# A change to a kernel

A Trainium2 kernel in raw Bass. Each change is traced through the code before it is run; then its result is given, and at the end why.

## The inputs

From the reference program:

~~~python
kernel_name = 'mk_rec_standalone_d1_rec_r8_13c186'
_drawn_inputs = setup_inputs
def setup_inputs(seed: int=0):
    np.random.seed(seed)
    _w = jnp.asarray
    def _rec_inputs():
        import jax
        import jax.numpy as jnp
        _rk = jax.random.key(seed)
        r_x = jax.random.randint(jax.random.fold_in(_rk, 1), (512, 26, 8), 0, 125000, jnp.int32)
        return r_x
    r_x = _rec_inputs()
    def _L0_rec_setup():
        import jax, jax.numpy as jnp
        import numpy as np
        V = 125000
        D = 64
        F = 26
        L = 8
        B = 512
        IN_DIM = F * D
        HIDDENS = (1024, 1024, 512)
        key = jax.random.key(seed)
        ks = jax.random.split(key, 4 + 4 * len(HIDDENS))
        inp = {}
        inp['x'] = jax.random.randint(ks[0], (B, F, L), 0, V, dtype=jnp.int64)
        inp['emb_table'] = jax.random.normal(ks[1], (V, D), dtype=jnp.float32) * 0.01
        ki = 2
        for i, h in enumerate(HIDDENS):
            inp[f'w1_{i}'] = jax.random.normal(ks[ki], (IN_DIM, h), dtype=jnp.float32) * 0.02
            inp[f'b1_{i}'] = jnp.zeros((h,), dtype=jnp.float32)
            inp[f'w2_{i}'] = jax.random.normal(ks[ki + 1], (h, IN_DIM), dtype=jnp.float32) * 0.02
            inp[f'b2_{i}'] = jnp.zeros((IN_DIM,), dtype=jnp.float32)
            ki += 2
        inp['lin_w'] = jax.random.normal(ks[ki], (IN_DIM, 1), dtype=jnp.float32) * 0.02
        inp['lin_b'] = jnp.zeros((1,), dtype=jnp.float32)
        return inp
    _L0_rec_all = _L0_rec_setup()
    _L0_rec_in = {k: v for k, v in _L0_rec_all.items() if k in ('emb_table', 'w1_0', 'b1_0', 'w2_0', 'b2_0', 'w1_1', 'b1_1', 'w2_1', 'b2_1', 'w1_2', 'b1_2', 'w2_2', 'b2_2', 'lin_w', 'lin_b')}
    del _L0_rec_all
    return {'r_x': r_x, 'L0_rec_emb_table': _L0_rec_in['emb_table'], 'L0_rec_w1_0': _L0_rec_in['w1_0'], 'L0_rec_b1_0': _L0_rec_in['b1_0'], 'L0_rec_w2_0': _L0_rec_in['w2_0'], 'L0_rec_b2_0': _L0_rec_in['b2_0'], 'L0_rec_w1_1': _L0_rec_in['w1_1'], 'L0_rec_b1_1': _L0_rec_in['b1_1'], 'L0_rec_w2_1': _L0_rec_in['w2_1'], 'L0_rec_b2_1': _L0_rec_in['b2_1'], 'L0_rec_w1_2': _L0_rec_in['w1_2'], 'L0_rec_b1_2': _L0_rec_in['b1_2'], 'L0_rec_w2_2': _L0_rec_in['w2_2'], 'L0_rec_b2_2': _L0_rec_in['b2_2'], 'L0_rec_lin_w': _L0_rec_in['lin_w'], 'L0_rec_lin_b': _L0_rec_in['lin_b']}
def setup_inputs(seed=0):
    import zlib
    import numpy as np
    out = dict(_drawn_inputs(seed))
    spreads = {'L0_rec_b1_0': (0.0, 0.8),
     'L0_rec_b2_0': (0.0, 0.429),
     'L0_rec_b1_1': (0.0, 0.8),
     'L0_rec_b2_1': (0.0, 0.8),
     'L0_rec_b1_2': (0.0, 2.0),
     'L0_rec_b2_2': (0.0, 2.0)}
    factors = {'L0_rec_emb_table': 8.0,
     'L0_rec_w1_0': 8.0,
     'L0_rec_w2_0': 8.0,
     'L0_rec_w1_1': 8.0,
     'L0_rec_w1_2': 6.874,
     'L0_rec_w2_2': 3.453}
    for name, (base, spread) in spreads.items():
        noise = np.random.default_rng([zlib.crc32(name.encode()), seed]).standard_normal(out[name].shape)
        drawn = base * np.exp(spread * noise) if base else spread * noise
        out[name] = jnp.asarray(drawn.astype(out[name].dtype))
    for name, factor in factors.items():
        out[name] = (out[name] * factor).astype(out[name].dtype)
    return out
~~~

## The kernel

This version passes the check below. Lines that stand in the diff are not repeated here, as marked.

~~~python
from contextlib import ExitStack
import concourse.bass as bass
from concourse import mybir
F32 = mybir.dt.float32
I32 = mybir.dt.int32
ALU = mybir.AluOpType
ACT = mybir.ActivationFunctionType
AX = mybir.AxisListType
P = 128
BATCH, FIELDS, LOOKUPS, DIM = 512, 26, 8, 64
IN_DIM = FIELDS * DIM
HIDDENS = (1024, 1024, 512)
LAYERS = len(HIDDENS)
FC = IN_DIM // P
FPC = P // DIM
HC = [h // P for h in HIDDENS]
QUADS = 4
# ... lines 18 to 34 stand in the diff
        self.first, self.width, self.base, self.chunks = first, width, base, chunks
class Tile:
# ... lines 37 to 47 stand in the diff
        quads = QUADS // self.side
        if quads > 1:
            return [Block(s * QUAD, QUAD, s * QCHUNKS, QCHUNKS) for s in range(quads)]
        return [Block(0, 2 * P, 0, 2), Block(2 * P, QUAD - 2 * P, 2, 1)]
    def rests(self):
        quads = QUADS // self.side
        return [(j, s * QUAD + QCHUNKS * P) for j in range(self.side) for s in range(quads)]
    def order(self, blocks, chunks):
        share = chunks // self.side
        return [(j * share + block.base + i, u) for u, block in enumerate(blocks)
                for j in range(self.side) for i in range(block.chunks)]
    def h_order(self, n):
        return self.order(self.h_blocks(n), HC[n])
# ... lines 61 to 91 stand in the diff
        self.columns = ALL[t].columns
        self.after = 0
def lay_out_chunks():
    chunks, held, at = [], [0] * RING, 0
    index = 0
    for tile in ALL:
        if tile.last:
            at = 0
        for k in range(FC):
            limit = LAST_RING if tile.last else RING
            if at + tile.columns > limit:
                at = 0
            chunk = Chunk(tile.t, k, at, index)
            chunk.after = max(held[at:at + tile.columns])
            for c in range(at, at + tile.columns):
                held[c] = len(chunks) + 1
# ... lines 108 to 151 stand in the diff
        def sem(name):
            return ctx.enter_context(nc.semaphore(name))
# ... lines 154 to 171 stand in the diff
            area = slot - SLOTS
            if area < RING // AREA:
                return rows[:, area * AREA * DIM:area * AREA * DIM + width]
            at = area - RING // AREA
            if at < 2:
                return w2[0][:, at, 0:width]
            at -= 2
            return w2[0][:, 2 + at // 3, at % 3 * 512:at % 3 * 512 + width]
# ... lines 180 to 193 stand in the diff
        bags_turned = sem("bags_turned")
        bags_copied = sem("bags_copied")
        bank_done = sem("bank_done")
        bank_copied = sem("bank_copied")
# ... lines 198 to 204 stand in the diff
        block = ctx.enter_context(nc.Block())
        @block.sync
        def _(sp):
            sp.dma_start(idx_all[:, 0:LOADED_FIRST], idx_d[:, 0:LOADED_FIRST]).then_inc(first_idx_in, 16)
# ... lines 209 to 230 stand in the diff
        @block.gpsimd
# ... lines 232 to 238 stand in the diff
                for g in range(chunk.columns):
                    nc.gpsimd.indirect_dma_start(
                        rows[:, (chunk.begin + g) * DIM:(chunk.begin + g + 1) * DIM], None, table_d,
                        bass.IndirectOffsetOnAxis(ap=idx_all[:, chunk.index + g:chunk.index + g + 1], axis=0),
                    ).then_inc(rows_in[at % LANDINGS], 16)
        @block.vector
        def _(dve):
            def add_rows(t, k):
                at = t * FC + k
                chunk = CHUNKS[at]
                dve.wait_ge(rows_in[at % LANDINGS], landed(at))
                if t and k == 0:
                    dve.wait_ge(bags_turned, bag_units_before(t))
                gathered = rows[:, chunk.begin * DIM:(chunk.begin + chunk.columns) * DIM]
                nc.vector.tensor_reduce(
# ... lines 254 to 333 stand in the diff
                nc.scalar.activation(y[:, 0:m], lin_ps[0:1, 0:m], ACT.Sigmoid,
                                     bias=lin_b[0:1, 0:1]).then_inc(y_ready, 1)
                if not tile.last:
                    act.wait_ge(y_ready, t + 1)
                    act.dma_start(out_d[:, FIRST_ROW[t]:FIRST_ROW[t] + m], y[:, 0:m]).then_inc(stored, 16)
# ... lines 339 to 464 stand in the diff
    import numpy as np
    import concourse.bacc as bacc
    from concourse.bass_utils import run_bass_kernel_spmd
    def given(name):
        return np.ascontiguousarray(inputs["L0_rec_" + name])
    x = np.asarray(inputs["r_x"])
    def by_partition(tile):
        part = x[FIRST_ROW[tile.t]:FIRST_ROW[tile.t] + tile.m]
        part = part.reshape(tile.m, FIELDS, tile.side, tile.lookups).transpose(2, 0, 1, 3)
        return part.reshape(P, FIELDS * tile.lookups)
    idx = np.ascontiguousarray(np.concatenate([by_partition(tile) for tile in ALL], axis=1))
    consts = np.zeros((P, CONSTS), np.float32)
    consts[:, IDENT:IDENT + P] = np.eye(P)
    consts[:, HALVES:HALVES + P // 2] = np.tile(np.eye(P // 2), (2, 1))
    consts[:, QUARTERS:QUARTERS + P // 4] = np.tile(np.eye(P // 4), (4, 1))
    def on_partitions(a):
        return a.reshape(-1, P).T
    params = np.ascontiguousarray(np.concatenate(
        [on_partitions(given(f"b1_{n}")) for n in range(3)] + [on_partitions(given(f"b2_{n}")) for n in range(3)]
        + [on_partitions(given("lin_w"))], axis=1))
    def quads(w):
        rows = w.shape[0]
# ... lines 487 to 493 stand in the diff
        arrays[f"w2_{n}"] = quads(given(f"w2_{n}"))
    nc = bacc.Bacc("TRN2", target_bir_lowering=False, num_devices=1)
# ... lines 496 to 502 stand in the diff
~~~

## The check

Each version is built for the chip and then run in the instruction-level simulator with its race detector on. The run must end, and the outputs must be finite and agree with the reference within bounds. A version can fail by a data race, a semaphore race, a deadlock, NaN or inf, wrong values, a read of memory that it has not written, or a refusal by the build. The simulator fills memory that was never written with NaN and refuses most reads of bytes that still belong to an earlier tile.

## Change 1, to the kernel above

~~~diff
--- before.py
+++ after.py
@@ -18,17 +18,18 @@
 QCHUNKS = FC // QUADS
 REST = P // QUADS
 QUAD = QCHUNKS * P + REST
-TILES = [128, 128, 128, 64, 32, 32]
+TILES = [32, 128, 128, 128, 64, 32]
 LAST = len(TILES) - 1
 FIRST_ROW = [sum(TILES[:t]) for t in range(len(TILES))]
-REDUCED_AFTER = [[1] * 6, [1] * 6, [2] * 6, [2] * 6, [1] * 6, [0] * 6]
-EARLY = [0] + [sum(r) for r in REDUCED_AFTER[:-1]]
-BAG_UNITS = [[4, 4, 4, 1]] * 5 + [[4, 4, 4, 1]]
-RING, LAST_RING = 80, 32
+ASIDE = {(128, 64): [1, 2, 2, 2, 2], (64, 32): [1, 2, 3, 2, 2]}
+REDUCED = {(32, 128): [0, 1, 1, 0], (128, 128): [0, 2, 2, 1], (128, 64): [1, 4, 4, 1], (64, 32): [1, 5, 4, 1]}
+REDUCED_IN = [REDUCED[pair] for pair in zip(TILES, TILES[1:])] + [[0] * 4]
+REDUCED_BEFORE = [0] + [sum(r) for r in REDUCED_IN[:-1]]
+BAG_UNITS = [4, 4, 4, 1]
+RING, LAST_RING = 64, 32
 AREA = 16
 LOADED_FIRST = 2 * FPC * LOOKUPS
-SLOTS = 6
-SLABS = LAYERS * FC
+SLOTS = 7
 HEAD = 2
 class Block:
     def __init__(self, first, width, base, chunks):
@@ -37,11 +38,16 @@
     def __init__(self, t):
         self.t, self.m = t, TILES[t]
         self.side = P // self.m
+        self.small = self.side > 1
         self.lookups = LOOKUPS // self.side
         self.columns = FPC * self.lookups
         self.last = t == LAST
+        self.aside = sum(ASIDE.get((TILES[t - 1], self.m), [])) if t else 0
+        self.bag_units = [1] * FC if self.small else BAG_UNITS
     def h_blocks(self, n):
         share = HIDDENS[n] // self.side
+        if self.small and n == 0:
+            return [Block(0, share, 0, share // P)]
         width = max(P, share // 2)
         return [Block(at, width, at // P, width // P) for at in range(0, share, width)]
     def f_blocks(self):
@@ -61,31 +67,54 @@
     def f_order(self):
         return self.order(self.f_blocks(), FC - 1) + [(FC - 1, len(self.f_blocks()))]
     def bag_order(self):
-        units = BAG_UNITS[self.t]
-        return list(enumerate(u for u, count in enumerate(units) for _ in range(count)))
-    def slabs(self):
-        return [(n, k) for n in range(LAYERS) for k, _ in (self.f_order() if n else self.bag_order())]
-    def h_bankwise(self, n):
-        return {1: 3, 2: 1, 4: 4}[self.side]
-    def f_bankwise(self, n):
-        return HC[n] // 2 if self.side == 4 else 4
+        return list(enumerate(u for u, count in enumerate(self.bag_units) for _ in range(count)))
+    def blocks_of(self, p):
+        return self.f_blocks() if p % 2 else self.h_blocks(p // 2)
+    def order_of(self, p):
+        if p % 2:
+            return self.h_order(p // 2)
+        return self.f_order() if p else self.bag_order()
+    def bankwise(self, p):
+        if p % 2:
+            return HC[p // 2] // 2 if self.side == 4 else 4
+        return {1: 3, 2: 1, 4: 4 if p else 1}[self.side]
+    def head(self, p):
+        return HEAD if p and len(self.blocks_of(p - 1)) > 1 else 0
+    def steps(self, p):
+        count, blocks = len(self.order_of(p)), len(self.blocks_of(p))
+        begin, head, whole = (0 if p else self.aside), self.head(p), count - self.bankwise(p)
+        return ([(at, 0) for at in range(begin, head)]
+                + [(at, s) for at in range(begin, whole) for s in range(1 if at < head else 0, blocks)]
+                + [(at, s) for s in range(blocks) for at in range(max(begin, whole), count) if s or at >= head])
+    def turns_at(self, p):
+        whole = len(self.order_of(p)) - self.bankwise(p)
+        return self.steps(p).index((whole + (self.bankwise(p) - 1) // 2, 1)) if len(self.blocks_of(p)) > 1 else None
+    def aside_at(self, p):
+        counts = [] if self.last or not ALL[self.t + 1].aside else ASIDE[self.m, TILES[self.t + 1]]
+        if not p or not counts or not counts[p - 1]:
+            return {}, {}
+        done, count = sum(counts[:p - 1]), counts[p - 1]
+        begin, end = self.head(p), len(self.steps(p)) - 2
+        if p % 2 == 0:
+            units = [u for _, u in self.order_of(p)]
+            begin = self.steps(p).index((units.index(1), 0))
+        if self.turns_at(p) is not None:
+            end = min(end, self.turns_at(p))
+        turned = {begin + (end - begin) * i // count: done + i for i in range(count)}
+        multiplied = {begin + (end - begin) * (2 * i + 1) // (2 * count) + 1: done + i for i in range(count)}
+        return turned, multiplied
 ALL = [Tile(t) for t in range(len(TILES))]
-def units_before(t, n=0, features=False):
-    at = 0
-    for tile in ALL[:t]:
-        at += sum(len(tile.h_blocks(i)) + len(tile.f_blocks()) + 1 for i in range(LAYERS))
-    tile = ALL[t]
-    at += sum(len(tile.h_blocks(i)) + len(tile.f_blocks()) + 1 for i in range(n))
-    return at + (len(tile.h_blocks(n)) if features else 0)
-def banks_before(t, n=0, features=False):
-    at = 0
-    for tile in ALL[:t]:
-        at += sum(len(tile.h_blocks(i)) + len(tile.f_blocks()) for i in range(LAYERS))
-    tile = ALL[t]
-    at += sum(len(tile.h_blocks(i)) + len(tile.f_blocks()) for i in range(n))
-    return at + (len(tile.h_blocks(n)) if features else 0)
+def units_before(t, p=0):
+    def of(tile, q):
+        return len(tile.blocks_of(q)) + q % 2
+    return sum(of(tile, q) for tile in ALL[:t] for q in range(2 * LAYERS)) + sum(of(ALL[t], q) for q in range(p))
+def features_before(t, n=0):
+    return sum(LAYERS * (len(tile.f_blocks()) + 1) for tile in ALL[:t]) + n * (len(ALL[t].f_blocks()) + 1)
+def banks_before(t, p=0):
+    return (sum(len(tile.blocks_of(q)) for tile in ALL[:t] for q in range(2 * LAYERS))
+            + sum(len(ALL[t].blocks_of(q)) for q in range(p)))
 def bag_units_before(t):
-    return sum(len(BAG_UNITS[i]) for i in range(t))
+    return sum(len(tile.bag_units) for tile in ALL[:t])
 class Chunk:
     def __init__(self, t, k, begin, index):
         self.t, self.k, self.begin, self.index = t, k, begin, index
@@ -108,44 +137,51 @@
             chunks.append(chunk)
             at += tile.columns
             index += tile.columns
-    return chunks
-CHUNKS = lay_out_chunks()
+    return chunks, held
+CHUNKS, HELD = lay_out_chunks()
 COLUMNS = sum(c.columns for c in CHUNKS)
 LANDINGS = 20
 def landed(at):
     return sum(16 * CHUNKS[i].columns for i in range(at % LANDINGS, at + 1, LANDINGS))
-def home(tile, i):
-    if not tile.last or i < FC:
-        return i % SLOTS
-    ring = [at % SLOTS for at in range(FC - SLOTS, FC)]
+def lay_out_slabs():
+    uses = []
+    for tile in ALL:
+        for p in range(2 * LAYERS):
+            order, last = tile.order_of(p), len(tile.blocks_of(p)) - 1
+            multiplied = tile.aside_at(p)[1]
+            for i, (at, s) in enumerate(tile.steps(p)):
+                if p % 2 == 0 and s == last:
+                    uses.append((tile.t, p // 2, order[at][0]))
+                if i in multiplied:
+                    uses.append((tile.t + 1, 0, multiplied[i]))
+    return uses
+USES = lay_out_slabs()
+USE = {use: i for i, use in enumerate(USES)}
+def lay_out_homes():
     areas = [SLOTS + a for a in range(RING // AREA)]
     w2 = SLOTS + len(areas)
-    inner = areas[LAST_RING // AREA:] + ring + areas[:LAST_RING // AREA] + [w2, w2 + 1]
-    if i < 2 * FC:
-        return inner[i - FC]
-    return w2 + 2 + i - 2 * FC
-def loads(t, i):
-    slot = home(ALL[t], i)
-    return (sum(home(ALL[b], at) == slot for b in range(t) for at in range(SLABS))
-            + sum(home(ALL[t], at) == slot for at in range(i + 1)))
-def used_before(t, i):
-    slot = home(ALL[t], i)
-    for b in range(t, -1, -1):
-        for at in reversed(range(i if b == t else SLABS)):
-            if home(ALL[b], at) == slot:
-                return b * SLABS + at + 1
-    return 0
+    inner = USE[LAST, 1, ALL[LAST].f_order()[0][0]]
+    ring = [(inner + i) % SLOTS for i in range(SLOTS)]
+    ends = areas[LAST_RING // AREA:] + ring + areas[:LAST_RING // AREA]
+    ends += [w2 + i for i in range(len(USES) - inner - len(ends))]
+    return [i % SLOTS for i in range(inner)] + ends
+HOMES = lay_out_homes()
+def loads(i):
+    return HOMES[:i + 1].count(HOMES[i])
+def used_before(i):
+    return max([at + 1 for at in range(i) if HOMES[at] == HOMES[i]], default=0)
 IDENT, HALVES, QUARTERS = 0, P, P + P // 2
 CONSTS = P + P // 2 + P // 4
 B1 = [0, HC[0], HC[0] + HC[1]]
 B2 = [sum(HC) + FC * n for n in range(3)]
 LIN_W = sum(HC) + 3 * FC
 PARAMS = LIN_W + FC
+BIAS_ROWS = 2 * LAYERS * QUADS
 def of_block(ap, tile, block):
     return ap.rearrange("p (j c) b -> p c j b", j=tile.side)[:, block.base:block.base + block.chunks]
 def by_side(ap, tile, block):
     return ap[:, 0:block.chunks * P].rearrange("p (i j b) -> p i j b", i=block.chunks, j=tile.side)
-def recommender(nc, idx_d, table_d, consts_d, params_d, lin_b_d, w1_d, w2_d, out_d):
+def recommender(nc, idx_d, table_d, consts_d, params_d, biases_d, lin_b_d, w1_d, w2_d, out_d):
     with ExitStack() as ctx:
         def sb(name, shape, dt=F32):
             return ctx.enter_context(nc.sbuf_tensor(name, shape, dt))
@@ -154,18 +190,23 @@
         idx_all = sb("idx_all", [P, COLUMNS], I32)
         rows = sb("rows", [P, RING * DIM])
         bags = sb("bags", [P, FC, P])
-        feat = sb("feat", [P, FC, P])
+        feats = [sb("feat0", [P, FC, P]), sb("feat1", [P, FC, P // 2])]
         hidden = sb("hidden", [P, max(HC), P])
         by_batch = sb("by_batch", [P, QUADS * QUAD])
-        summed = [sb(f"summed{i}", [P, 512]) for i in range(2)]
         consts = sb("consts", [P, CONSTS])
         params = sb("params", [P, PARAMS])
+        biases = sb("biases", [BIAS_ROWS, QUAD])
         lin_b = sb("lin_b", [1, 1])
         y = sb("y", [1, P])
         slots = [sb(f"slot{i}", [P, max(HIDDENS)]) for i in range(SLOTS)]
         w2 = [sb(f"w2_{n}_sb", [P, HC[n], IN_DIM]) for n in range(3)]
         ident = consts[:, IDENT:IDENT + P]
         sums = {2: consts[:, HALVES:HALVES + P // 2], 4: consts[:, QUARTERS:QUARTERS + P // 4]}
+        places = []
+        for tile in ALL:
+            places.append(1 - places[-1] if tile.aside else 0)
+        def feat_of(tile):
+            return feats[places[tile.t]][:, :, 0:tile.m]
         def slab_at(slot, width):
             if slot < SLOTS:
                 return slots[slot][:, 0:width]
@@ -180,14 +221,18 @@
         def bank(name):
             return ctx.enter_context(nc.psum_tensor(name, [P, 512], F32))
         acc = [bank(f"acc{i}") for i in range(QUADS)]
+        first_acc = bank("first_acc")
         turned = [bank(f"turned{i}") for i in range(2)]
         lin_ps = bank("lin_ps")
+        def sum_of(tile, p, s):
+            return first_acc if tile.small and p == 0 else acc[s]
+        def bag_bank(tile, u):
+            return lin_ps if u < tile.aside else turned[u % 2]
         first_idx_in = sem("first_idx_in")
         idx_in = sem("idx_in")
         small_in = sem("small_in")
         w2_in = [sem(f"w2_{n}_in") for n in range(3)]
-        homes = sorted({home(tile, i) for tile in ALL for i in range(SLABS)})
-        slab_in = {slot: sem(f"slab_in{slot}") for slot in homes}
+        slab_in = {slot: sem(f"slab_in{slot}") for slot in sorted(set(HOMES))}
         slabs_used = sem("slabs_used")
         rows_in = [sem(f"rows_in{i}") for i in range(LANDINGS)]
         rows_added = sem("rows_added")
@@ -198,7 +243,6 @@
         unit_turned = sem("unit_turned")
         unit_added = sem("unit_added")
         unit_ready = sem("unit_ready")
-        residual_ready = sem("residual_ready")
         lin_done = sem("lin_done")
         y_ready = sem("y_ready")
         stored = sem("stored")
@@ -209,22 +253,18 @@
             sp.dma_start(idx_all[:, LOADED_FIRST:], idx_d[:, LOADED_FIRST:]).then_inc(idx_in, 16)
             sp.dma_start(consts[:, :], consts_d).then_inc(small_in, 16)
             sp.dma_start(params[:, :], params_d).then_inc(small_in, 16)
+            sp.dma_start(biases[:, :], biases_d).then_inc(small_in, 16)
             sp.dma_start(lin_b[:, :], lin_b_d).then_inc(small_in, 16)
-            def load(tile, i):
-                n, k = tile.slabs()[i]
-                slot = home(tile, i)
-                before = used_before(tile.t, i)
+            for i, (t, n, k) in enumerate(USES):
+                slot, before = HOMES[i], used_before(i)
                 if before:
                     sp.wait_ge(slabs_used, before)
                 if SLOTS <= slot < SLOTS + RING // AREA:
-                    early = slot - SLOTS >= LAST_RING // AREA
-                    sp.wait_ge(rows_added, LAST * FC if early else len(TILES) * FC)
+                    area = (slot - SLOTS) * AREA
+                    sp.wait_ge(rows_added, max(HELD[area:area + AREA]))
                 elif slot >= SLOTS + RING // AREA and not before:
-                    sp.wait_ge(bank_done, banks_before(LAST, 1))
+                    sp.wait_ge(bank_done, banks_before(LAST, 2))
                 sp.dma_start(slab_at(slot, HIDDENS[n]), w1_d[n][k * P:(k + 1) * P, :]).then_inc(slab_in[slot], 16)
-            for tile in ALL:
-                for i in range(SLABS):
-                    load(tile, i)
             sp.wait_ge(y_ready, len(TILES))
             sp.dma_start(out_d[:, FIRST_ROW[LAST]:BATCH], y[:, 0:TILES[LAST]]).then_inc(stored, 16)
             sp.wait_ge(stored, 16 * len(TILES))
@@ -232,7 +272,7 @@
         def _(pool):
             pool.wait_ge(first_idx_in, 16)
             for at, chunk in enumerate(CHUNKS):
-                if chunk.index == LOADED_FIRST:
+                if chunk.index <= LOADED_FIRST < chunk.index + chunk.columns:
                     pool.wait_ge(idx_in, 16)
                 if chunk.after:
                     pool.wait_ge(rows_added, chunk.after)
@@ -254,80 +294,85 @@
                     bags[:, k, :].rearrange("p (f d) -> p f d", f=FPC),
                     gathered.rearrange("p (f l d) -> p f d l", f=FPC, d=DIM),
                     AX.X, ALU.add).then_inc(rows_added, 1)
-            def add(unit, u, out, turned_ap, other):
-                dve.wait_ge(unit_turned, unit + 1)
-                if u >= 2:
-                    dve.wait_ge(unit_ready, unit - 1)
-                nc.vector.tensor_tensor(out, turned_ap, other, ALU.add).then_inc(unit_added, 1)
-            dve.wait_ge(small_in, 48)
+            def add_features(u, features, turned_ap):
+                dve.wait_ge(unit_turned, u + 1)
+                nc.vector.tensor_tensor(features, turned_ap, features, ALU.add).then_inc(unit_added, 1)
             for tile in ALL:
-                t, m = tile.t, tile.m
-                for k in range(EARLY[t], FC):
+                t, m, feat = tile.t, tile.m, feat_of(tile)
+                for k in range(REDUCED_BEFORE[t], FC):
                     add_rows(t, k)
                 done = 0
-                for n in range(LAYERS):
-                    blocks = tile.h_blocks(n)
-                    bias = params[:, B1[n]:B1[n] + HC[n]].unsqueeze(2).to_broadcast([P, HC[n], m])
-                    first = units_before(t, n)
-                    for s, b in enumerate(blocks):
-                        add(first + s, first + s, by_side(summed[(first + s) % 2], tile, b),
-                            by_side(turned[(first + s) % 2], tile, b), of_block(bias, tile, b))
-                    dve.wait_ge(bank_done, banks_before(t, n, True))
-                    nc.vector.tensor_tensor(feat[:, :, 0:m], feat[:, :, 0:m],
-                                            params[:, B2[n]:B2[n] + FC].unsqueeze(2).to_broadcast([P, FC, m]),
-                                            ALU.add).then_inc(residual_ready, 1)
-                    for _ in range(REDUCED_AFTER[t][2 * n]):
+                for n in range(LAYERS + 1):
+                    for _ in range(REDUCED_IN[t][n]):
                         add_rows(t + 1, done)
                         done += 1
-                    dve.wait_ge(residual_ready, t * LAYERS + n + 1)
-                    blocks = tile.f_blocks()
-                    first = units_before(t, n, True)
-                    for s, b in enumerate(blocks):
-                        add(first + s, first + s, by_side(summed[(first + s) % 2], tile, b),
-                            by_side(turned[(first + s) % 2], tile, b), of_block(feat[:, 0:FC - 1, 0:m], tile, b))
-                    u = first + len(blocks)
-                    add(u, u, summed[u % 2][:, 0:m], turned[u % 2][:, 0:m], feat[:, FC - 1, 0:m])
-                    for _ in range(REDUCED_AFTER[t][2 * n + 1]):
-                        add_rows(t + 1, done)
-                        done += 1
+                    if n < LAYERS:
+                        u = units_before(t, 2 * n + 1)
+                        for b in tile.f_blocks():
+                            add_features(u, of_block(feat[:, 0:FC - 1], tile, b), by_side(turned[u % 2], tile, b))
+                            u += 1
+                        add_features(u, feat[:, FC - 1], turned[u % 2][:, 0:m])
         @block.scalar
         def _(act):
             for n in range(LAYERS):
                 act.dma_start(w2[n][:, :, :], w2_d[n].rearrange("(k p) n -> p k n", p=P)).then_inc(w2_in[n], 16)
             def copy_bags(tile, u):
-                begin, count = sum(BAG_UNITS[tile.t][:u]), BAG_UNITS[tile.t][u]
-                unit = bag_units_before(tile.t) + u
-                act.wait_ge(bags_turned, unit + 1)
-                nc.scalar.activation(feat[:, begin:begin + count, 0:tile.m],
-                                     turned[unit % 2][:, 0:count * tile.m].rearrange("p (k b) -> p k b", k=count),
+                begin, count = sum(tile.bag_units[:u]), tile.bag_units[u]
+                act.wait_ge(bags_turned, bag_units_before(tile.t) + u + 1)
+                nc.scalar.activation(feat_of(tile)[:, begin:begin + count],
+                                     bag_bank(tile, u)[:, 0:count * tile.m].rearrange("p (k b) -> p k b", k=count),
                                      ACT.Copy).then_inc(bags_copied, 1)
-            def copy_bank(bank_index, s, b):
-                act.wait_ge(bank_done, bank_index + 1)
-                nc.scalar.activation(by_batch[:, b.first:b.first + b.width], acc[s][:, 0:b.width],
+            def copy_bank(tile, p, s):
+                b = tile.blocks_of(p)[s]
+                act.wait_ge(bank_done, banks_before(tile.t, p) + s + 1)
+                nc.scalar.activation(by_batch[:, b.first:b.first + b.width], sum_of(tile, p, s)[:, 0:b.width],
                                      ACT.Copy).then_inc(bank_copied, 1)
-            def rectify(unit, out, source):
-                act.wait_ge(unit_added, unit + 1)
-                nc.scalar.activation(out, source, ACT.Relu).then_inc(unit_ready, 1)
-            def product(tile, blocks, first_bank, first_unit, target, copy_first):
-                for s in range(len(blocks) + 1):
-                    if copy_first and s < len(blocks):
-                        copy_bank(first_bank + s, s, blocks[s])
-                    if s:
-                        u = first_unit + s - 1
-                        rectify(u, of_block(target, tile, blocks[s - 1]), by_side(summed[u % 2], tile, blocks[s - 1]))
-                    if not copy_first and s < len(blocks):
-                        copy_bank(first_bank + s, s, blocks[s])
+            def rectify_hidden(tile, n, s):
+                b, u = tile.h_blocks(n)[s], units_before(tile.t, 2 * n) + s
+                act.wait_ge(unit_turned, u + 1)
+                if tile.small:
+                    last = nc.scalar.activation(of_block(hidden[:, 0:HC[n], 0:tile.m], tile, b),
+                                                by_side(turned[u % 2], tile, b), ACT.Relu)
+                else:
+                    for i in range(b.chunks):
+                        at = B1[n] + b.base + i
+                        last = nc.scalar.activation(hidden[:, b.base + i, :], turned[u % 2][:, i * P:(i + 1) * P],
+                                                    ACT.Relu, bias=params[:, at:at + 1])
+                last.then_inc(unit_ready, 1)
+            def rectify_features(tile, n, s):
+                feat, blocks = feat_of(tile), tile.f_blocks()
+                act.wait_ge(unit_added, features_before(tile.t, n) + s + 1)
+                if tile.small and s < len(blocks):
+                    features = of_block(feat[:, 0:FC - 1], tile, blocks[s])
+                    last = nc.scalar.activation(features, features, ACT.Relu)
+                elif tile.small:
+                    last = nc.scalar.activation(feat[:, FC - 1], feat[:, FC - 1], ACT.Relu)
+                else:
+                    for k in range(blocks[s].base, blocks[s].base + blocks[s].chunks) if s < len(blocks) else [FC - 1]:
+                        last = nc.scalar.activation(feat[:, k], feat[:, k], ACT.Relu,
+                                                    bias=params[:, B2[n] + k:B2[n] + k + 1])
+                last.then_inc(unit_ready, 1)
+            act.wait_ge(small_in, 64)
             for tile in ALL:
                 t, m = tile.t, tile.m
-                for u in range(len(BAG_UNITS[t])):
+                for u in range(tile.aside, len(tile.bag_units)):
                     copy_bags(tile, u)
-                for n in range(LAYERS):
-                    product(tile, tile.h_blocks(n), banks_before(t, n), units_before(t, n), hidden[:, 0:HC[n], 0:m],
-                            False)
-                    product(tile, tile.f_blocks(), banks_before(t, n, True), units_before(t, n, True),
-                            feat[:, 0:FC - 1, 0:m], tile.last and n == LAYERS - 1)
-                    u = units_before(t, n, True) + len(tile.f_blocks())
-                    rectify(u, feat[:, FC - 1, 0:m], summed[u % 2][:, 0:m])
+                for p in range(2 * LAYERS):
+                    n, blocks = p // 2, tile.blocks_of(p)
+                    for k in sorted(tile.aside_at(p)[0].values()):
+                        copy_bags(ALL[t + 1], k)
+                    copy_first = tile.last and p == 2 * LAYERS - 1
+                    for s in range(len(blocks) + 1):
+                        if copy_first and s < len(blocks):
+                            copy_bank(tile, p, s)
+                        if s and p % 2:
+                            rectify_features(tile, n, s - 1)
+                        elif s:
+                            rectify_hidden(tile, n, s - 1)
+                        if not copy_first and s < len(blocks):
+                            copy_bank(tile, p, s)
+                    if p % 2:
+                        rectify_features(tile, n, len(blocks))
                 if t:
                     act.wait_ge(stored, 16 * t)
                 act.wait_ge(lin_done, t + 1)
@@ -339,126 +384,153 @@
         @block.tensor
         def _(pe):
             def turn_bags(tile, u):
-                begin, count = sum(BAG_UNITS[tile.t][:u]), BAG_UNITS[tile.t][u]
-                unit, m = bag_units_before(tile.t) + u, tile.m
+                begin, count, m = sum(tile.bag_units[:u]), tile.bag_units[u], tile.m
+                unit = bag_units_before(tile.t) + u
                 pe.wait_ge(rows_added, tile.t * FC + begin + count)
                 if u >= 2:
                     pe.wait_ge(bags_copied, unit - 1)
                 for i in range(count):
-                    out, bag = turned[unit % 2][:, i * m:(i + 1) * m], bags[:, begin + i, :]
-                    if tile.side == 1:
+                    out, bag = bag_bank(tile, u)[:, i * m:(i + 1) * m], bags[:, begin + i, :]
+                    if tile.small:
+                        last = nc.tensor.matmul(out, bag, sums[tile.side], start=True, stop=True)
+                    else:
                         last = nc.tensor.transpose(out, bag, ident)
-                    else:
-                        last = nc.tensor.matmul(out, bag, sums[tile.side], start=True, stop=True)
                 last.then_inc(bags_turned, 1)
-            def turn(tile, u, bank_index, b):
-                pe.wait_ge(bank_copied, bank_index + 1)
+            def turn(tile, p, s):
+                b, u = tile.blocks_of(p)[s], units_before(tile.t, p) + s
+                pe.wait_ge(bank_copied, banks_before(tile.t, p) + s + 1)
                 if u >= 2:
-                    pe.wait_ge(unit_added, u - 1)
+                    pe.wait_ge(unit_ready, u - 1)
                 for i in range(b.chunks):
                     at = b.first + i * P
                     last = nc.tensor.transpose(turned[u % 2][:, i * P:(i + 1) * P], by_batch[:, at:at + P], ident)
                 last.then_inc(unit_turned, 1)
-            def turn_rest(tile, n):
-                m = tile.m
-                u = units_before(tile.t, n, True) + len(tile.f_blocks())
-                pe.wait_ge(unit_added, u - 1)
+            def turn_rest(tile, p):
+                m, u = tile.m, units_before(tile.t, p) + len(tile.blocks_of(p))
+                pe.wait_ge(unit_ready, u - 1)
                 for q, (j, rest) in enumerate(tile.rests()):
                     last = nc.tensor.matmul(turned[u % 2][q * REST:(q + 1) * REST, 0:m], by_batch[:, rest:rest + REST],
                                             ident[:, j * m:(j + 1) * m], start=True, stop=True)
                 last.then_inc(unit_turned, 1)
-            def product(tile, n, order, source, before_unit, blocks, share, first_bank, first_unit, slab, bankwise,
-                        head, last_turn):
-                t, m = tile.t, tile.m
-                def weights_at(at):
-                    if slab is None:
-                        return w2[n][:, order[at][0], :]
-                    return slab_at(home(tile, slab + at), HIDDENS[n])
+            def add_bias(tile, p, s):
+                n, b, m = p // 2, tile.blocks_of(p)[s], tile.m
+                quad = QUAD if p % 2 else HIDDENS[n] // QUADS
+                for j in range(tile.side):
+                    at = j * QUADS // tile.side * quad + b.first
+                    for column in range(0, b.width, quad):
+                        row = (0 if p % 2 else LAYERS * QUADS) + n * QUADS + (at + column) // quad
+                        width, first = min(b.width, quad), (at + column) % quad
+                        last = nc.tensor.matmul(sum_of(tile, p, s)[j * m:(j + 1) * m, column:column + width],
+                                                ident[0:BIAS_ROWS, row:row + 1].to_broadcast([BIAS_ROWS, m]),
+                                                biases[:, first:first + width], start=column == 0, stop=False)
+                return last
+            def first_step(tile, k, stop):
+                use, share = USE[tile.t, 0, k], HIDDENS[0] // tile.side
+                slab = slab_at(HOMES[use], HIDDENS[0])
+                pe.wait_ge(bags_copied, bag_units_before(tile.t) + k + 1)
+                pe.wait_ge(slab_in[HOMES[use]], 16 * loads(use))
+                for j in range(tile.side):
+                    last = nc.tensor.matmul(first_acc[j * tile.m:(j + 1) * tile.m, 0:share], feat_of(tile)[:, k],
+                                            slab[:, j * share:(j + 1) * share], start=False, stop=stop)
+                return last
+            def product(tile, p):
+                t, m, n, side = tile.t, tile.m, p // 2, tile.side
+                order, blocks, steps = tile.order_of(p), tile.blocks_of(p), tile.steps(p)
+                head, turns_at = tile.head(p), tile.turns_at(p)
+                turned_at, multiplied_at = tile.aside_at(p)
+                source = hidden[:, :, 0:m] if p % 2 else feat_of(tile)
+                share = (IN_DIM if p % 2 else HIDDENS[n]) // side
+                before, ends = len(blocks) - 1, len(order) - 1
                 def arrive(at):
-                    before_unit(order[at][1], at == 0 or order[at][1] != order[at - 1][1])
-                    if slab is not None:
-                        pe.wait_ge(slab_in[home(tile, slab + at)], 16 * loads(t, slab + at))
+                    k, unit = order[at]
+                    if at == 0 or unit != order[at - 1][1]:
+                        if p == 0:
+                            if tile.last or unit == 0:
+                                turn_bags(tile, unit)
+                            if not tile.last and unit + 1 < len(tile.bag_units):
+                                turn_bags(tile, unit + 1)
+                            pe.wait_ge(bags_copied, bag_units_before(t) + unit + 1)
+                        else:
+                            if p % 2 == 0 and unit == 1:
+                                turn_rest(tile, p - 1)
+                            pe.wait_ge(unit_ready, units_before(t, p - 1) + unit + 1)
+                    if p % 2 == 0:
+                        use = USE[t, n, k]
+                        pe.wait_ge(slab_in[HOMES[use]], 16 * loads(use))
                 def step(at, s):
-                    for j in range(tile.side):
+                    k = order[at][0]
+                    weights = w2[n][:, k, :] if p % 2 else slab_at(HOMES[USE[t, n, k]], HIDDENS[n])
+                    for j in range(side):
                         column = j * share + blocks[s].first
-                        last = nc.tensor.matmul(acc[s][j * m:(j + 1) * m, 0:blocks[s].width],
-                                                source[:, order[at][0], 0:m],
-                                                weights_at(at)[:, column:column + blocks[s].width],
-                                                start=at == 0, stop=at == len(order) - 1)
-                        if slab is None and at == s == j == 0:
+                        last = nc.tensor.matmul(acc[s][j * m:(j + 1) * m, 0:blocks[s].width], source[:, k],
+                                                weights[:, column:column + blocks[s].width],
+                                                start=at == 0 and not tile.small, stop=at == ends)
+                        if p % 2 and at == s == j == 0 and not tile.small:
                             last.then_inc(slabs_used, 1)
                     return last
-                whole = len(order) - bankwise
-                for at in range(head):
-                    arrive(at)
-                    last = step(at, 0)
-                    if slab is not None and len(blocks) == 1:
+                if tile.small and head:
+                    begun = add_bias(tile, p, 0)
+                    if p % 2:
+                        begun.then_inc(slabs_used, 1)
+                for i, (at, s) in enumerate(steps):
+                    if i == head:
+                        if p:
+                            turn(tile, p - 1, len(tile.blocks_of(p - 1)) - 1)
+                        if tile.small:
+                            for later in range(1 if head else 0, len(blocks)):
+                                begun = add_bias(tile, p, later)
+                                if p % 2 and later == 0:
+                                    begun.then_inc(slabs_used, 1)
+                    if s == 0:
+                        arrive(at)
+                    last = step(at, s)
+                    if at == ends:
+                        last.then_inc(bank_done, 1)
+                    elif p % 2 == 0 and s == before:
                         last.then_inc(slabs_used, 1)
-                if last_turn:
-                    last_turn()
-                for at in range(whole):
-                    if at >= head:
-                        arrive(at)
-                    for s in range(0 if at >= head else 1, len(blocks)):
-                        last = step(at, s)
-                    if slab is not None and (at >= head or len(blocks) > 1):
-                        last.then_inc(slabs_used, 1)
-                for s in range(len(blocks)):
-                    for at in range(whole, len(order)):
-                        if s == 0 and at >= head:
-                            arrive(at)
-                        if s or at >= head:
-                            last = step(at, s)
-                        if at == len(order) - 1:
-                            last.then_inc(bank_done, 1)
-                        elif slab is not None and s == len(blocks) - 1:
-                            last.then_inc(slabs_used, 1)
-                        if s and at - whole == (bankwise - 1) // 2:
-                            turn(tile, first_unit + s - 1, first_bank + s - 1, blocks[s - 1])
-                s = len(blocks) - 1
-                return lambda: turn(tile, first_unit + s, first_bank + s, blocks[s])
-            pe.wait_ge(small_in, 48)
+                    if i in turned_at:
+                        turn_aside(ALL[t + 1], turned_at[i])
+                    if i in multiplied_at:
+                        first_step(ALL[t + 1], multiplied_at[i], False).then_inc(slabs_used, 1)
+                    if i == turns_at:
+                        turn(tile, p, 0)
+                    elif turns_at is not None and s > 1 and at - (len(order) - tile.bankwise(p)) == (
+                            tile.bankwise(p) - 1) // 2:
+                        turn(tile, p, s - 1)
+            def turn_aside(tile, k):
+                if k == 0:
+                    pe.wait_ge(y_ready, tile.t - 1)
+                    add_bias(tile, 0, 0)
+                turn_bags(tile, k)
+            def first_product(tile):
+                if not tile.aside:
+                    add_bias(tile, 0, 0)
+                for k in range(tile.aside, FC):
+                    if k in (tile.aside, FC - 1):
+                        turn_bags(tile, k)
+                    if k + 1 < FC - 1:
+                        turn_bags(tile, k + 1)
+                    last = first_step(tile, k, k == FC - 1)
+                    last.then_inc(*((slabs_used, 1) if k < FC - 1 else (bank_done, 1)))
+            pe.wait_ge(small_in, 64)
             for n in range(LAYERS):
                 pe.wait_ge(w2_in[n], 16)
             for tile in ALL:
                 t, m = tile.t, tile.m
-                def bags_first(u, new):
-                    if new:
-                        if tile.last or u == 0:
-                            turn_bags(tile, u)
-                        if not tile.last and u + 1 < len(BAG_UNITS[t]):
-                            turn_bags(tile, u + 1)
-                        pe.wait_ge(bags_copied, bag_units_before(t) + u + 1)
-                def hidden_first(n):
-                    def before_unit(u, new):
-                        if new:
-                            pe.wait_ge(unit_ready, units_before(t, n) + u + 1)
-                    return before_unit
-                def features_first(n):
-                    def before_unit(u, new):
-                        if new and u == 1:
-                            turn_rest(tile, n)
-                        if new:
-                            pe.wait_ge(unit_ready, units_before(t, n, True) + u + 1)
-                    return before_unit
-                last_turn = None
-                for n in range(LAYERS):
-                    blocks = tile.h_blocks(n)
-                    last_turn = product(tile, n, tile.f_order() if n else tile.bag_order(), feat,
-                                        features_first(n - 1) if n else bags_first, blocks, HIDDENS[n] // tile.side,
-                                        banks_before(t, n), units_before(t, n), n * FC, tile.h_bankwise(n),
-                                        HEAD if n else 0, last_turn)
-                    last_turn = product(tile, n, tile.h_order(n), hidden, hidden_first(n), tile.f_blocks(),
-                                        IN_DIM // tile.side, banks_before(t, n, True), units_before(t, n, True), None,
-                                        tile.f_bankwise(n), HEAD if len(blocks) > 1 else 0, last_turn)
-                before_unit, seen = features_first(LAYERS - 1), None
-                last_turn()
+                for p in range(2 * LAYERS):
+                    if tile.small and p == 0:
+                        first_product(tile)
+                    else:
+                        product(tile, p)
+                blocks = tile.f_blocks()
+                turn(tile, 2 * LAYERS - 1, len(blocks) - 1)
                 if t:
                     pe.wait_ge(y_ready, t)
                 for at, (k, unit) in enumerate(tile.f_order()):
-                    before_unit(unit, unit != seen)
-                    seen = unit
-                    last = nc.tensor.matmul(lin_ps[0:1, 0:m], params[:, LIN_W + k:LIN_W + k + 1], feat[:, k, 0:m],
+                    if unit == 1 and tile.f_order()[at - 1][1] == 0:
+                        turn_rest(tile, 2 * LAYERS - 1)
+                    pe.wait_ge(unit_ready, units_before(t, 2 * LAYERS - 1) + unit + 1)
+                    last = nc.tensor.matmul(lin_ps[0:1, 0:m], params[:, LIN_W + k:LIN_W + k + 1], feat_of(tile)[:, k],
                                             start=at == 0, stop=at == FC - 1)
                 last.then_inc(lin_done, 1)
 def kernel(**inputs):
@@ -487,7 +559,12 @@
         whole = w[:, :QUADS * QCHUNKS * P].reshape(rows, QUADS, QCHUNKS * P)
         rest = w[:, QUADS * QCHUNKS * P:].reshape(rows, QUADS, REST)
         return np.ascontiguousarray(np.concatenate([whole, rest], axis=2).reshape(rows, IN_DIM))
-    arrays = {"idx": idx, "table": given("emb_table"), "consts_in": consts, "params_in": params,
+    biases = np.zeros((BIAS_ROWS, QUAD), np.float32)
+    for n in range(3):
+        biases[n * QUADS:(n + 1) * QUADS] = quads(given(f"b2_{n}").reshape(1, IN_DIM)).reshape(QUADS, QUAD)
+        row = (LAYERS + n) * QUADS
+        biases[row:row + QUADS, 0:HIDDENS[n] // QUADS] = given(f"b1_{n}").reshape(QUADS, HIDDENS[n] // QUADS)
+    arrays = {"idx": idx, "table": given("emb_table"), "consts_in": consts, "params_in": params, "biases_in": biases,
               "lin_b_in": given("lin_b").reshape(1, 1)}
     for n in range(3):
         arrays[f"w1_{n}"] = given(f"w1_{n}")
@@ -496,7 +573,7 @@
     d = {name: nc.dram_tensor(name, a.shape, mybir.dt.from_np(a.dtype), kind="ExternalInput").ap()
          for name, a in arrays.items()}
     out = nc.dram_tensor("out", (1, BATCH), F32, kind="ExternalOutput").ap()
-    recommender(nc, d["idx"], d["table"], d["consts_in"], d["params_in"], d["lin_b_in"],
+    recommender(nc, d["idx"], d["table"], d["consts_in"], d["params_in"], d["biases_in"], d["lin_b_in"],
                 [d[f"w1_{n}"] for n in range(3)], [d[f"w2_{n}"] for n in range(3)], out)
     r = run_bass_kernel_spmd(nc, [arrays], core_ids=[0])
     return r.results[0]["out"].reshape(BATCH, 1)
~~~

### Trace

1. Hunks in order.
- Constants: the tile order starts with 32, `ASIDE` and `REDUCED` are added, `RING` becomes 64, `SLOTS` becomes 7.
- `Tile`: `small`, `aside`, per-chunk `bag_units`, one block for small p = 0, `steps`, `turns_at`, `aside_at`.
- Counters are re-indexed by p. `USES` and `HOMES` replace `slabs` and `home`.
- Buffers: `feats[0..1]` replace `feat`; `biases` is new; `summed` is gone; `first_acc` is a new bank; `lin_ps` also holds bags turned aside.
- Semaphores: `residual_ready` is gone, `small_in` reaches 64, `slabs_used` also counts aside steps.
- SP loads follow `USES`; Pool changes its index test.
- DVE adds into `feat` in place. ACT does the relu with bias, from PSUM for hidden units.
- PE gains `add_bias`, `first_step`, `turn_aside`, `first_product`, and `product` walks `steps`. The host builds `biases`.

2. Space. Bytes per partition: w2 20·1664·4 = 133120; feats 6656 + 3328; bags 6656; rows 16384; idx 832·4 = 3328; hidden 4096; by_batch 6656; consts 896; params 288; biases 1664; y 512; lin_b 4; slots 7·4096 = 28672. The sum is 212260 against about 212,800 (about 208 KiB), so about 540 bytes remain, which also covers padding of `lin_b`. PSUM: 4 + 1 + 2 + 1 = 8 banks. Both fit.

3. Is the bias accumulation legal? `start=column == 0` clears bits over the bank in the quadrants written (the Trainium skill's PSUM page). With m = 64 or 32, each side j owns whole quadrants. For m = 64, p = 0, the second 256 columns find clear bits and overwrite, then `first_step` adds with `start=False`. Rows reach 3·4 + 2·4 + 3 = 23, inside 24. Side 4, p = 2, block 1: first = 128, width = 128, inside the row. No fault here.

4. Who writes the new reads first? `biases`, `consts`, `params` and `lin_b` give 4·16 = 64, which PE and ACT both wait for. DVE no longer reads params. `feat` is filled by `copy_bags`, and PE waits `bags_copied` before using it. The in-place add waits `unit_turned`, which PE raises after the even product's reads; the relu waits `unit_added`. The dropped `residual_ready` therefore guards nothing left.

5. Places: tiles 0 to 3 use feats[0], tile 4 feats[1] (64 wide), tile 5 feats[0]. Tile 5's bags are copied during tile 4, after PE has issued tile 3's last matmuls, and matmuls complete in order. Ordered.

6. Does the DVE supply rows in time? For (128, 64), totals before the odd products are 1, 5, 9; the aside needs through p = 1, 3, 5 are 1, 5, 9. For (64, 32): 1, 6, 10 against 1, 6, 10. The counts meet exactly, with no hang there.

7. `slabs_used` follows `USES`: the final use of an even product raises `bank_done`, and the next odd product raises the missing one at its first matmul or at `add_bias`, before any aside step. Last tile: 26 − 11 = 15 uses land in w2[0], the first two 1024 wide, the others at chunks 2 to 6. Counts agree.

8. `lin_ps` for bags: `bag_bank` returns `lin_ps` for every `u < tile.aside`, so successive units share the same columns 0:m. `turn_bags` waits `bags_copied, unit - 1`, which covers units through u − 2 only. What guards unit u − 1? Within one product only `first_step(u - 1)`, which waits for that copy, provided it is issued before the next turn. In `product`, however, `if i in turned_at` stands before `if i in multiplied_at`, so the indices must differ strictly.

9. Indices for tile 3 (side 1).
- p = 1: 32 steps, `turns_at` 21, begin 2, count 1: turn at 2, multiply at 12.
- p = 2: whole = 10, begin 6, end 24, count 2: turns 6 and 15, multiplies 11 and 20.
- p = 3: begin 2, end 21: turns 2 and 11, multiplies 7 and 17.
- p = 4 is like p = 2.
Each first multiply precedes the next turn, so the single bank is protected here.

10. p = 5 of tile 3: HC[2] = 4, `bankwise` = 4, whole = 0, head = 2. Steps: (0,0), (1,0), (2,0), (3,0), (0,1), (1,1), and so on, 16 in all. `turns_at` is the index of (0 + 3//2, 1) = (1,1), which is 5. Begin = 2, end = min(14, 5) = 5, count = 2, done = 7.
- turned: 2 + 0 = 2 → unit 7; 2 + 3//2 = 3 → unit 8.
- multiplied: 2 + 3//4 + 1 = 3 → unit 7; 2 + 9//4 + 1 = 5 → unit 8.
At i = 3 PE turns unit 8 first and multiplies unit 7 afterwards.

11. Could another wait order the copy of unit 7 before the turn of unit 8? The turn waits `rows_added`, raised by DVE, which does not depend on that copy, and `bags_copied` ≥ base + 7, met by units 0 to 6. Step (3,0) has the same hidden unit as (2,0), so `arrive` adds no `unit_ready` wait; the one at i = 2 belongs to the rectify that ACT does before the bag copies. So ACT may read `lin_ps[:, 0:64]` for unit 7 while PE's matmul for unit 8 writes it. Nothing orders the pair, and the PSUM page counts same-bank access by two engines as a collision too.

12. Tile 4, p = 5, repeats it: 8 steps, head 2, `turns_at` 5, count 2, turns at 2 and 3, multiplies at 3 and 5. Units 8 and 9 of tile 5 meet in `lin_ps[:, 0:32]`.

13. Remaining places: `first_acc` reuse in tile 4 follows `turn(tile, 0, 0)` at i = 0, which waits for its copy. `turned` banks at a new tile are free, since the lin loop waited for every unit. Both close.

14. Weighing: the space margin is thin but positive, and no cyclic wait was found. The missing order between ACT's read and PE's write of `lin_ps` follows from fixed indices on every schedule. If timing happened to favour the copy, values would be right, yet the detector looks for the missing order. The forecast is a data race at tile 3, p = 5.

Verdict before the run: it fails with a data race (chance of passing: 7 in 100).

### Result

The version failed with a data race.

~~~text
PsumBankConflict: PSUM bank conflict (core 0): Activation READ(lin_ps) and the earlier PE WRITE(lin_ps) both use PSUM bank 7, partitions 0-31, and nothing orders them: the earlier instruction is PE instruction #1202 and engine Activation is only synchronized with PE instructions through #1200.
Prior Instruction I-5708 :  PE Matmult wait:S[bags_copied]>=32 out=[dt.float32@lin_ps_set:[[512, 128], [1, 64]]] in=[dt.float32@consts_set+128:[[224, 128], [1, 64]], dt.float32@bags_set+1024:[[1664, 128], [1, 128]]] start_tensor_calc=True stop_tensor_calc=True tile_size=(128, 128) tile_position=(0, 0)  update:S[bags_turned]++1
Current Instruction I-3847 : ACT Activation wait:S[bags_turned]>=33 out=[dt.float32@feat1_set+448:[[832, 128], [1, 64]]] in=[dt.float32@lin_ps_set:[[512, 128], [1, 64]], 0, 1, 0] func=ActivationFunctionType.Copy  update:S[bags_copied]++1
~~~

## Trying a fix

Steps 10 and 11 found this. Tile 4 starts at bag unit 25: the PE line's `bags_copied` 32 and bags offset 1024 name unit 8, the Activation line's `bags_turned` 33 and feat1 offset 448 name unit 7. The one-bank reuse in `lin_ps` needs a wait for unit u - 1.

~~~diff
--- before.py
+++ after.py
@@ -388,5 +388,7 @@
                 unit = bag_units_before(tile.t) + u
                 pe.wait_ge(rows_added, tile.t * FC + begin + count)
-                if u >= 2:
+                if 0 < u < tile.aside:
+                    pe.wait_ge(bags_copied, unit)
+                elif u >= 2:
                     pe.wait_ge(bags_copied, unit - 1)
                 for i in range(count):
~~~

Before unit 8 is turned, PE now waits for `bags_copied` 33, the end of unit 7's copy; the same line covers tile 5's units 8 and 9. A cycle does not arise: ACT's copy of unit 7 needs only its own turn and the last hidden turn, both issued earlier. Units outside `lin_ps` keep the two-bank wait, and no count or space changes. The remaining risk is a second fault in tiles 4 or 5, hidden so far. Chance of passing: 87 in 100.

The patched version passed the check.

The run confirms the wait for `lin_ps` in the simulator; the patched version was not run on a chip. It cures the fault and keeps the work set aside. PE gives up only the unsafe overlap of a turn with the copy before it; at the other aside turns `first_step` had already waited for that copy. The line also covers units 8 and 9 of tile 5, a pair that no run tested alone.

## Why change 1 failed

The rule that decides is in the message and on the Trainium skill's PSUM page: accesses by two engines to one bank and quadrant must be ordered. Before the change every bag unit went to `turned[unit % 2]`, so a wait for unit u - 2 was enough, and `lin_ps` held only the last product, guarded by `y_ready`. A chip is exposed too: overlap raises `PSUM_COLLISION` and can corrupt the read, and an earlier overwrite would feed wrong bags.

The trace in hindsight. Step 10 decided it, with the index collision at `i = 3`; step 11 excluded every other wait. The failing run names only tile 3's pair. Tile 4's pair of step 12 follows from the same arithmetic (turns 2 and 3, multiplies 3 and 5) and is ordered in the patched version by the same wait. The pass of the patched version supports, within the simulator, the closings on space, supply of rows, bias accumulation and `first_acc`.

To carry over. When side work is interleaved at computed step indices and reuses one PSUM bank, compute the indices for every product, the shortest first, and check that each consume is issued before the next produce; here a consume index equal to or above the next produce index breaks that order, because the turn is issued first within a step. A wait written for two alternating banks is one unit short for a single bank; put the wait for the last use in front of the overwrite itself, so that it does not depend on the interleaving.
